# A change to a kernel

A Trainium2 kernel in raw Bass. Each change is traced through the code before it is run; then its result is given, and at the end why.

## The inputs

From the reference program:

~~~python
kernel_name = 'mk_seq_preln_d1_jaxref_r4_48b1ac'
~~~

The reference program's inputs, by name, type and shape:

~~~text
L0_attn_q_x: float32 [16, 512, 256]
L0_attn_ln1_w: float32 [256]
L0_attn_ln1_b: float32 [256]
L0_attn_wq: float32 [256, 256]
L0_attn_bq: float32 [256]
L0_attn_wk: float32 [256, 256]
L0_attn_bk: float32 [256]
L0_attn_wv: float32 [256, 256]
L0_attn_bv: float32 [256]
L0_attn_wo: float32 [256, 256]
L0_attn_bo: float32 [256]
L0_attn_ln2_w: float32 [256]
L0_attn_ln2_b: float32 [256]
L0_attn_fc_w: float32 [256, 1024]
L0_attn_fc_b: float32 [1024]
L0_attn_proj_w: float32 [1024, 256]
L0_attn_proj_b: float32 [256]
L0_ffn_gate_w: float32 [8, 256]
L0_ffn_w_up: float32 [8, 768, 256]
L0_ffn_w_down: float32 [8, 256, 384]
L0_ffn_sg_gate: float32 [384, 256]
L0_ffn_sg_up: float32 [384, 256]
L0_ffn_sg_down: float32 [256, 384]
~~~

## The kernel

This version passes the check below. Parts that the changes do not touch are left out, as marked.

~~~python
from contextlib import ExitStack
import concourse.bass as bass
from concourse import mybir
FP32 = mybir.dt.float32
BF16 = mybir.dt.bfloat16
INT32 = mybir.dt.int32
UINT32 = mybir.dt.uint32
ALU = mybir.AluOpType
ACT = mybir.ActivationFunctionType
AX = mybir.AxisListType
P = 128
TOKENS = 16 * 512
D = 256
KC = D // P
HEADS = 16
HD = D // HEADS
MLP = 4 * D
FCH = MLP // P
EXPERTS = 8
HALF = 384
HCH = HALF // P
TPB = 4
BLOCK = TPB * P
BLOCKS = TOKENS // BLOCK
EPS = 1e-5
SUB = 2
TILE = SUB * P
REGION = TOKENS + TILE
SORTED_TILES = 2 * TOKENS // TILE + EXPERTS - 1
SPARE_TILES = EXPERTS
ROW = D + 4
C_TOK, C_W0, C_W1, C_E0 = D, D + 1, D + 2, D + 3
EXU = KC * 2 * HALF
EXW = EXU + HCH * D
POOL_TILE = 3
SPLIT = 2
POOL_HEADS = 6
RANKS_AT = 5
ORDER = (POOL_TILE, 0, 1, 2)
POOL_STEPS = 14
HH = HEADS * HD
def build(nc, x, wqkv, b_tok, ln1w, ln1b, ln2w, ln2b, wo, fc_w, fc_b, proj_w, gate_w, sg_up, sg_down,
          experts, out):
    ctx = ExitStack()
    with ctx:
        def sb(name, shape, dt=FP32):
            return ctx.enter_context(nc.sbuf_tensor(name, shape, dt))
        def sem(name):
            return ctx.enter_context(nc.semaphore(name))
        x_blk = x.rearrange("(b t p) d -> b p t d", t=TPB, p=P)
        out_blk = out[0:TOKENS, :].rearrange("(b t p) d -> b p t d", t=TPB, p=P)
        rows_sorted = nc.dram_tensor("rows_sorted", [EXPERTS * REGION + SPARE_TILES * TILE, ROW], FP32,
# ... lines 53 to 61 left out
        exp_dn = sb("exp_dn", [P, EXPERTS, EXW - EXU])
# ... lines 63 to 66 left out
        bias_bf = sb("bias_bf", [P, 5 * D], BF16)
        ident = sb("ident", [P, P])
        xin = sb("xin", [P, TPB, D])
        xnT = [sb(f"xnT{j}", [P, KC, P]) for j in range(2)]
        eqk = [sb(f"eqk{j}", [P, 2 * D]) for j in range(2)]
        v_dve = [sb(f"v_dve{j}", [P, HD, HEADS]) for j in range(2)]
        v_pool = sb("v_pool", [P, HEADS, HD])
        fqk_pool = sb("fqk_pool", [P, 2 * D])
        prod = sb("prod", [P, HEADS * HH])
        prod_pool = sb("prod_pool", [P, HEADS * HH])
        qkv = [sb(f"qkv{j}", [P, HEADS, HD]) for j in range(2)]
        s_pool = sb("s_pool", [P, HEADS + POOL_HEADS, HEADS])
# ... lines 79 to 84 left out
        hid = sb("hid", [P, FCH, BLOCK])
        x3T = sb("x3T", [P, KC, BLOCK])
        x1 = [sb(f"x1_{j}", [P, TPB, D]) for j in range(2)]
        rows = [sb(f"rows{j}", [P, TPB, ROW]) for j in range(2)]
        sg_g = sb("sg_g", [P, HCH, BLOCK])
        sg_u = sb("sg_u", [P, HCH, BLOCK])
# ... lines 91 to 93 left out
        rs_a = sb("rs_a", [P, 4, TPB])
# ... lines 95 to 97 left out
        sum_c = sb("sum_c", [P, TPB])
        mean_c = sb("mean_c", [P, TPB])
        square_c = sb("square_c", [P, TPB])
        sq_c = sb("sq_c", [P, TPB])
# ... lines 102 to 107 stand in the diff
        square_a = sb("square_a", [P, TPB])
        act_junk = sb("act_junk", [P, TPB, D], BF16)
        neg_1 = sb("neg_1", [P, 1])
        act_tmp = sb("act_tmp", [P, 4])
# ... lines 112 to 114 left out
        iota_r = sb("iota_r", [P, EXPERTS])
# ... lines 116 to 119 left out
        free_row = sb("free_row", [P, EXPERTS])
# ... lines 121 to 124 left out
        iota_p = sb("iota_p", [P, 1])
# ... lines 126 to 143 left out
        w_row = [piece(SUB) for _ in range(2)]
        tok_i = [piece(SUB).bitcast(INT32) for _ in range(2)]
        w_tmp = piece(3 * SUB)
        meta = piece(SUB * (ROW - D)).rearrange("p (a r) -> p a r", a=SUB)
        yg = [piece_pool(SUB * D) for _ in range(2)]
        tab_first = piece_pool(SORTED_TILES)
# ... lines 150 to 156 stand in the diff
            bank(n) for n in ("p_xT", "p_q0", "p_q1", "p_v", "p_b0", "p_b1", "p_b2", "p_b3"))
        p_qk = (p_q0, p_q1)
        def small(j):
# ... lines 160 to 169 left out
        tail_0, tail_1 = (b[:, D + 64:2 * D] for b in p_qk)
        neg_top = tail_1[:, 0:TPB]
        first2 = tail_1[:, 32:32 + 2 * TPB].rearrange("p (s t) -> p s t", s=2)
        rank = tail_0[:, 48:48 + TPB * EXPERTS].rearrange("p (t e) -> p t e", t=TPB)
# ... lines 174 to 179 stand in the diff
        weights_in = [sem(f"weights_in{j}") for j in range(3)]
        experts_in = sem("experts_in")
        pool_const = sem("pool_const")
        const_ready = sem("const_ready")
        tmp_ready = sem("tmp_ready")
        bias_ready = sem("bias_ready")
        xin_loaded = sem("xin_loaded")
        ln1_sum = sem("ln1_sum")
        ln1_mean = sem("ln1_mean")
        ln1_var = sem("ln1_var")
# ... lines 190 to 194 left out
        xhat_ready = sem("xhat_ready")
# ... lines 196 to 200 left out
        feat_ready = sem("feat_ready")
        pq_free = sem("pq_free")
        pool_v_used = sem("pool_v_used")
        pool_qk_used = sem("pool_qk_used")
        pool_s = sem("pool_s")
        pool_qkv = sem("pool_qkv")
# ... lines 207 to 212 stand in the diff
        a_ready = sem("a_ready")
        wo_psum = sem("wo_psum")
        ln2_var = sem("ln2_var")
# ... lines 216 to 251 left out
        init_stored = sem("init_stored")
# ... lines 253 to 268 left out
        def wait(eng, s, value):
            if not isinstance(value, int) or value > 0:
                eng.wait_ge(s, value)
        def stand_alone(eng):
            eng.sem_inc(waits_passed, 1)
        class Chain:
# ... lines 275 to 279 left out
            def later(self, ins):
                self.n += 1
                ins.then_inc(self.s, 1)
                return self.n
            def reached(self, n):
                self.eng.wait_ge(self.s, self.base + n)
            def sync(self):
                self.eng.wait_ge(self.s, self.base + self.n)
# ... lines 288 to 293 left out
        def announce(eng, ins, s, value):
            ins.then_inc(s, 1)
            eng.wait_ge(s, value)
# ... lines 297 to 309 left out
        def stages(c):
            return (not isinstance(c, int) or c < BLOCKS, not isinstance(c, int) or c < BLOCKS - 1,
                    *(not isinstance(c, int) or s <= c < BLOCKS + s for s in (1, 2, 3)))
        block = ctx.enter_context(nc.Block())
        @block.sync
        def _(sp):
            sp.dma_start(xin[:], x_blk[0]).then_inc(xin_loaded, 16)
# ... lines 317 to 334 stand in the diff
                    wait(sp, x1_read, 2 * (c - 1))
                    sp.dma_start(xres[:], x_blk[bass.ds(c - 1, 1)].rearrange("b p t d -> p (b t) d")
                                 ).then_inc(xres_loaded, 16)
                if more:
                    wait(sp, xT_psum, 4 * (c + 1))
# ... lines 340 to 347 stand in the diff
                wait(sp, out_ready, c - 2)
                sp.dma_start(out_blk[bass.ds(c - 3, 1)].rearrange("b p t d -> p (b t) d"), x1[(j + 1) % 2][:]
                             ).then_inc(out_stored, 16)
            periods(sp, body)
            def load(k, j):
                row = sp.value_load(tab_row[0:1, bass.ds(k, 1)], min_val=0,
                                    max_val=EXPERTS * REGION + (SPARE_TILES - 1) * TILE)
                wait(sp, gT_psum, k - 1)
                wait(sp, xg_meta, k - 1)
                sp.dma_start(xg[j], rows_sorted[bass.ds(row, TILE), :].rearrange("(a p) r -> p a r", p=P)
                             ).then_inc(xg_loaded[j], 16)
            def load_up(k, j):
                e = sp.value_load(tab_ei[0:1, bass.ds(k, 1)], min_val=0, max_val=EXPERTS - 1)
                wait(sp, gu_psum, HCH * (k - 1))
                sp.dma_start(exp_up[j][:], experts[bass.ds(e, 1), :, 0:EXU].rearrange("a p n -> p (a n)")
                             ).then_inc(up_loaded[j], 16)
            sp.wait_ge(pads_at, 1)
            sp.wait_ge(init_stored, 48)
            for e in range(EXPERTS):
                row = sp.value_load(pad_at[0:1, e:e + 1], min_val=0, max_val=EXPERTS * REGION - TILE)
                sp.dma_start(rows_sorted[bass.ds(row, TILE), :],
                             rows_sorted[EXPERTS * REGION:EXPERTS * REGION + TILE, :]).then_inc(pads_stored, 16)
            sp.wait_ge(tables_ready, 1)
            load_up(0, 0)
            load_up(1, 1)
            sp.wait_ge(pads_stored, 16 * EXPERTS)
            sp.wait_ge(scattered, 16 * 2 * TPB * BLOCKS)
# ... lines 375 to 385 left out
            sp.wait_ge(out_stored, 16 * BLOCKS)
            for j in range(2):
                sp.wait_ge(added[j], 16 * SORTED_TILES)
        @block.gpsimd
        def _(pool):
# ... lines 391 to 393 left out
            g.affine_select(out=ident[:], in_=ident[:], compare_op=ALU.not_equal, fill=1.0, base=0,
                            pattern=[[-1, P]], channel_multiplier=1).then_inc(pool_const, 1)
            done(g.memset(ones_bf[:], 1.0))
            g.affine_select(out=before_bf[:], in_=ones_bf[:], compare_op=ALU.is_gt, fill=0.0, base=0,
                            pattern=[[1, P]], channel_multiplier=-1).then_inc(pool_const, 1)
            g.iota(iota_e[:], [[1, EXPERTS]], base=0, channel_multiplier=0,
                   allow_small_or_imprecise_dtypes=True).then_inc(pool_const, 1)
            g.iota(iota_r[:], [[REGION, EXPERTS]], base=0, channel_multiplier=0,
                   allow_small_or_imprecise_dtypes=True).then_inc(pool_const, 1)
            g.iota(tok[:], [[P, TPB]], base=-BLOCK, channel_multiplier=1,
                   allow_small_or_imprecise_dtypes=True).then_inc(pool_const, 1)
            g.iota(iota_p[:], [[0, 1]], base=0, channel_multiplier=1,
                   allow_small_or_imprecise_dtypes=True).then_inc(pool_const, 1)
            def halve_once(at, w, n):
                done(g.tensor_tensor(prod_pool[:, at:at + n * w], prod_pool[:, at:at + n * w],
                                     prod_pool[:, at + n * w:at + 2 * n * w], ALU.add))
            def halve(dst, at=0, first=8):
                w = dst.shape[-1]
                n = first
                while n > 1:
# ... lines 414 to 427 stand in the diff
                return z.rearrange("p h e -> p (h e)")
            def by_head(k):
                return k.rearrange("p (g d) -> p d g", d=HD)
            def heads(c):
                wait(pool, feat_ready, 4 * c + SPLIT + 1)
                own = slice(HEADS, HEADS + POOL_HEADS)
                features = eqk[SPLIT % 2]
# ... lines 435 to 440 left out
            def scatter(c, j):
# ... lines 442 to 444 left out
                for s in range(2):
                    for t in range(TPB):
                        pool.indirect_dma_start(
                            out=rows_sorted[:, :],
                            out_offset=bass.IndirectOffsetOnAxis(
                                ap=slot[:, s * TPB + t:s * TPB + t + 1], axis=0),
                            in_=rows[j % 2][:, t, :], in_offset=None).then_inc(scattered, 16)
# ... lines 452 to 459 stand in the diff
                                          HEADS), pool_qk_used, c + 1)
                if core:
                    wait(pool, attn_ready, c)
                    done(halve(flat(s_pool[:, 0:HEADS, :])))
                if stage_d and stage_c:
                    gate_shared(c)
                if stage_b:
# ... lines 467 to 469 left out
                    pool.dma_start(xres[:].rearrange("p t d -> p (t d)"), xmid[:].rearrange("p t d -> p (t d)"),
                                   accum_op=ALU.add).then_inc(xsum_ready, 16)
# ... lines 472 to 477 left out
                if isinstance(c, int) and c == BLOCKS:
                    g.iota(iota_k, [[1, SORTED_TILES]], base=0, channel_multiplier=0,
                           allow_small_or_imprecise_dtypes=True).then_inc(pool_const, 1)
                    g.iota(iota_w, [[16, SORTED_TILES + 1]], base=0, channel_multiplier=0,
                           allow_small_or_imprecise_dtypes=True).then_inc(pool_const, 1)
            periods(pool, body, done, 2 * POOL_STEPS)
            pool.wait_ge(out_stored, 16 * BLOCKS)
            pool.wait_ge(init_stored, 48)
            pool.wait_ge(tables_ready, 1)
            def add(k, j):
# ... lines 488 to 491 left out
                for a in range(SUB):
                    pool.wait_ge(y_ready, SUB * k + a + 1)
# ... lines 494 to 508 left out
        def _(act):
# ... lines 510 to 518 left out
            def take_qkv(c, u):
                n = 4 * c + u
                wait(act, qkv_psum, n + 1)
                wait(act, feat_ready, n - 1)
                if u == 0:
                    wait(act, share_qk_used, c)
                a.activation(eqk[u % 2][:], p_qk[u % 2][:], ACT.Exp, bias=neg_1[:, 0:1])
                if u == 0:
                    wait(act, pool_v_used, c)
                    ins = a.activation(v_pool[:],
                                       p_v[:, 0:D].rearrange("p (e h) -> p h e", h=HEADS), ACT.Copy)
                else:
# ... lines 531 to 540 stand in the diff
                if i == 0:
                    wait(act, xin_loaded, 16 * (b + 1))
                    wait(act, ln1_scale, TPB * b)
                if i < TPB:
                    a.activation(act_junk[:, i, :], xin[:, i, :], ACT.Copy, accum_out=sum_a[:, i:i + 1]
                                 ).then_inc(ln1_sum, 1)
                    return
                if i == TPB:
                    act.wait_ge(ln1_sum, TPB * (b + 1))
                    a.activation(mean_a[:], sum_a[:], ACT.Copy, scale=-1.0 / D).then_inc(ln1_mean, 1)
                    act.wait_ge(ln1_mean, b + 1)
                t = i - TPB
                a.activation(act_junk[:, t, :], xin[:, t, :], ACT.Square, bias=mean_a[:, t:t + 1],
                             accum_out=square_a[:, t:t + 1]).then_inc(ln1_var, 1)
            def ln1_scales(b):
                act.wait_ge(ln1_var, TPB * (b + 1))
                a.activation(sq_a[:, 0, :], square_a[:], ACT.Ln, bias=eps_1[:, 0:1], scale=1.0 / D).then_inc(ln1_log, 1)
# ... lines 558 to 561 left out
                a.activation(rs_a[:, 0:2], sq_a[:], ACT.Exp, scale=-0.5).then_inc(ln1_std, 1)
                act.wait_ge(ln1_std, b + 1)
                for t in range(TPB):
                    a.activation(rs_a[:, 2:4, t], rs_a[:, 0:2, t], ACT.Copy, scale=mean_a[:, t:t + 1]
                                 ).then_inc(ln1_scale, 1)
            def keep_scales(c):
                act.wait_ge(ln1_scale, TPB * (c + 1))
                wait(act, a_ready, TPB * c)
# ... lines 570 to 576 stand in the diff
                    a.activation(dst[:, k, :], bnk[:], ACT.Copy).then_inc(ready, 1)
            def take_shared(c, parts):
                wait(act, down_psum, c - 2)
                banks = shared_bank if stages(c)[2] else shared_last
                for n in parts:
                    wait(act, up_psum, 2 * HCH * (c - 2) + n + 1)
                    dst, func = ((sg_g, ACT.Silu), (sg_u, ACT.Copy))[n % 2]
                    a.activation(dst[:, n // 2, :], banks[n][:], func).then_inc(up_taken, 1)
# ... lines 585 to 592 left out
            def ln3_scales(c, j, k):
# ... lines 594 to 600 left out
                a.activation(mean_c[:, half], sum_c[:, half], ACT.Copy, scale=-1.0 / D).then_inc(ln3_mean, 1)
# ... lines 602 to 615 left out
            def normed_rows(n, j):
                wait(act, ln3_scale, TPB * n)
                if isinstance(n, int) and n == 1:
                    act.wait_ge(init_stored, 48)
                wait(act, scattered, 16 * 2 * TPB * (n - 2))
                norm(lambda t: rows[j % 2][:, t, 0:D], lambda t: x1[j % 2][:, t, :], rs_c, rows_ready)
            def token_numbers(c, j):
# ... lines 623 to 628 stand in the diff
                    take_pair(bT, c, (p_b0, p_b1), attnT_psum, attnT_ready)
                if core:
                    take_x(c, 3)
                if stage_b:
# ... lines 633 to 657 left out
                if stage_b:
# ... lines 659 to 663 left out
                    for f in range(FCH):
                        wait(act, fc_psum, FCH * (c - 1) + f + 1)
                        a.activation(hid[:, f, :], (p_b2, p_b3)[f % 2][:], ACT.Gelu,
                                     bias=fcb_sb[:, f:f + 1]).then_inc(gelu_ready, 1)
                        if more:
                            ln1_sums(c + 1, f)
                table_exp_ln()
                if stage_c:
                    wait(act, gap_ready, c - 1)
# ... lines 673 to 681 stand in the diff
                if stage_b and (more or not core):
                    ln3_scales(c, j, 0)
                    ln3_scales(c, j, 1)
                if more:
# ... lines 686 to 696 left out
                if core and not more:
                    table_exp_ln()
                    ln3_scales(c, j, 0)
                    ln3_scales(c, j, 1)
# ... lines 701 to 708 stand in the diff
            take_x(0, 0)
            take_x(0, 1)
            take_qkv(0, 0)
# ... lines 712 to 714 left out
            def take_gT(k, j):
                act.wait_ge(gT_psum, k + 1)
                wait(act, gu_psum, HCH * (k - 1))
                a.activation(xgT[j], p_xT[:], ACT.Copy).then_inc(gT_ready, 1)
# ... lines 719 to 749 left out
        def _(dve):
            v = nc.vector
            done = Chain(dve, dve_done)
            def stats(src, mv):
                for t in range(TPB):
                    done.later(v.bn_stats(st6[:, t, :], src(t)))
                averages(mv)
# ... lines 757 to 762 left out
            def scales_b(std, scale, c):
                wait(dve, std, c)
                v.scalar_tensor_tensor(rs_b[:, 1, :], mv_b[:, :, 0], -1.0, rs_b[:, 0, :],
                                                     ALU.mult, ALU.mult).then_inc(scale, 1)
            def features(c, u):
                n = 4 * c + u
                wait(dve, qkv_taken, n + 1)
                y, e = p_qk[u % 2], eqk[u % 2]
                def feature(out, lo, hi):
                    return v.scalar_tensor_tensor(out[:, lo:hi], e[:, lo:hi], 1.0, y[:, lo:hi], ALU.min, ALU.max)
                if u == 0:
                    done.later(feature(fqk_pool, 0, D))
                    swapped, k_e, k_y = (z[:, D:2 * D].rearrange(f"p ({order}) -> p g d", d=HD)
                                         for z, order in ((fqk_pool, "d g"), (e, "g d"), (y, "g d")))
                    v.scalar_tensor_tensor(swapped, k_e, 1.0, k_y, ALU.min, ALU.max).then_inc(feat_ready, 1)
                else:
                    own = own_heads(u) * HD
                    done.later(feature(e, D, 2 * D))
                    if own < D:
                        done.later(feature(e, own, D))
                    feature(y, 0, own).then_inc(feat_ready, 1)
                    dve.wait_ge(feat_ready, n + 1)
            def own_heads(u):
# ... lines 786 to 798 stand in the diff
                    p_qk[u % 2][:, lo * HEADS:hi * HEADS],
                    prod[:, lo * HH:hi * HH].rearrange("p (a d) -> p a d", d=HD), AX.X, ALU.add))
            def totals(u, at):
                done.sync()
                n = own_heads(u)
                done.later(v.tensor_reduce(at, p_qk[u % 2][:, 0:n * HEADS].rearrange("p (h g) -> p h g", h=n),
                                           AX.X, ALU.add))
            def products_2(c, u, free, lo=0, hi=None):
                done.sync()
                hi = own_heads(u) if hi is None else hi
                n = hi - lo
                ins = v.tensor_tensor(
# ... lines 811 to 824 left out
            def guard(at, src=None):
                done.later(v.tensor_scalar(at, at if src is None else src, 1e-6, None, ALU.add))
            def inverse(at):
                done.later(v.reciprocal(at, at))
            def divide(t, lo, src, at):
                n = src.shape[1]
                return v.tensor_tensor(
                    attn[:, t, lo * HD:(lo + n) * HD].rearrange("p (h e) -> p h e", h=n), src,
# ... lines 833 to 838 stand in the diff
                wait(dve, wo_psum, c)
                flat = xmid[:].rearrange("p t d -> p (t d)")
                for k, bnk in enumerate((p_b2, p_b3)):
                    done.later(v.tensor_tensor(flat[:, 512 * k:512 * k + 512],
                                               flat[:, 512 * k:512 * k + 512], bnk[:], ALU.add))
                done.sync()
                stats(lambda t: xmid[:, t, :], mv_b)
                v.tensor_scalar(sq_b[:], mv_b[:, :, 1], 1.0, EPS, ALU.mult, ALU.add).then_inc(ln2_var, 1)
            def residual_2(c, j, k):
# ... lines 848 to 854 left out
                v.tensor_tensor(flat[:, 512 * k:512 * k + 512], res[:, 512 * k:512 * k + 512], (p_b0, p_b1)[k][:],
                                ALU.add).then_inc(x1_read, 1)
            def choose(c, j):
# ... lines 858 to 868 left out
                v.tensor_tensor(gap[:], top_v[:, :, 1], neg_top, ALU.add).then_inc(gap_ready, 1)
# ... lines 870 to 880 left out
            def place(c):
# ... lines 882 to 891 left out
                v.tensor_tensor(free_row[:], free_row[:], p_route[:, RANKS + n:RANKS + n + EXPERTS],
                                              ALU.add).then_inc(ranks_read, 1)
# ... lines 894 to 897 left out
            def weights(c, j):
# ... lines 899 to 902 left out
                v.tensor_tensor(rows[j % 2][:, :, C_W1], gap_e[:], gap_1, ALU.mult).then_inc(slots_ready, 1)
            def finish(c, j):
                wait(dve, down_psum, c - 2)
                flat = x1[(j + 1) % 2][:].rearrange("p t d -> p (t d)")
                done.later(v.tensor_tensor(flat[:, 0:512], flat[:, 0:512], p_b0[:], ALU.add))
                v.tensor_tensor(flat[:, 512:1024], flat[:, 512:1024], p_b1[:], ALU.add).then_inc(out_ready, 1)
            def body(c, j):
# ... lines 910 to 915 stand in the diff
                if core:
                    sums_1(1, 0, half)
                if stage_b:
# ... lines 919 to 974 left out
                if core:
                    wait(dve, pool_s, c + 1)
# ... lines 977 to 980 left out
                if core:
                    products_2(c, 3, True, half, HEADS)
                    if more:
                        wait(dve, pool_qk_used, c + 1)
                        features(c + 1, 0)
                        dve.wait_ge(feat_ready, 4 * c + 5)
# ... lines 987 to 991 left out
                if core:
                    wait(dve, pool_qkv, c + 1)
# ... lines 994 to 999 left out
                    if more:
                        dve.sem_inc(pq_free, 1)
            done(v.memset(neg_1[:], -1.0))
            done(v.memset(eps_1[:], EPS))
            done(v.memset(block_1[:], float(BLOCK)))
# ... lines 1005 to 1016 stand in the diff
                        done(ins)
# ... lines 1018 to 1032 stand in the diff
            def tables():
                announce(dve, v.tensor_scalar(pad_at[:], free_row[:], iota_p[:, 0:1], None, ALU.add), pads_at, 1)
                done(v.tensor_tensor(tiles_f, free_row[:], iota_r[:], ALU.subtract))
                done(v.tensor_scalar(cnt_i, tiles_f, float(TILE - 1), None, ALU.add))
                done(v.tensor_scalar(cnt_i, cnt_i, TILE.bit_length() - 1, None, ALU.arith_shift_right))
# ... lines 1038 to 1043 left out
                dve.wait_ge(pool_const, 8)
# ... lines 1045 to 1060 left out
            def gate_last():
                wait(dve, shared_h, BLOCKS - 1)
                for i in range(HCH):
                    wait(dve, up_taken, 2 * HCH * (BLOCKS - 1) + 2 * (i + 1))
                    ins = v.tensor_tensor(sg_g[:, i, :], sg_g[:, i, :], sg_u[:, i, :], ALU.mult)
# ... lines 1066 to 1072 left out
            def keep_meta(k, j):
                dve.wait_ge(xg_loaded[j], 16 * (k // 2 + 1) if isinstance(k, int) else 8 * (k - j) + 16)
                announce(dve, v.tensor_copy(meta, xg[j][:, :, D:ROW]), xg_meta, k + 1)
            def meta_weights(k, j):
# ... lines 1077 to 1079 left out
                mine, first, second = (w_tmp[:, i * SUB:(i + 1) * SUB] for i in range(3))
# ... lines 1081 to 1085 left out
            def gated(k, j):
                wait(dve, y_psum, k - 1)
                for i in range(HCH):
                    dve.wait_ge(g_act, HCH * k + i + 1)
                    at = slice(i * TILE, (i + 1) * TILE)
# ... lines 1091 to 1103 left out
            tile(SORTED_TILES - 1, 0)
        @block.tensor
        def _(pe):
            t_ = nc.tensor
# ... lines 1108 to 1114 stand in the diff
                                           xin[:, ORDER[u], k * P:(k + 1) * P], ident[:])
                    ins.then_inc(xT_psum, 1)
                else:
                    wait(pe, xnT_ready, n + 1)
                    wait(pe, qkv_taken, n)
                    wait(pe, pq_free, n - 1)
                    parts = ((p_qk[u % 2], 0, 512), (p_v, 512, 768))
                    for bnk, lo, hi in parts:
                        for k in range(KC):
                            t_.matmul(bnk[:, 0:hi - lo], xnT[u % 2][:, k, :], wqkv_sb[:, k, lo:hi],
                                      start=k == 0, stop=False)
                    if isinstance(n, int) and n == 0:
                        pe.wait_ge(bias_ready, 1)
                    for bnk, lo, hi in parts:
                        ins = t_.matmul(bnk[:, 0:hi - lo], ones_bf[:], bias_bf[:, lo:hi],
                                        start=False, stop=True)
                    ins.then_inc(qkv_psum, 1)
            def transpose_block(src, banks, ready, tile_ready=None):
                for t in range(TPB):
                    if tile_ready:
                        tile_ready(t)
                    for k, bnk in enumerate(banks):
                        ins = t_.transpose(bnk[:, t * P:(t + 1) * P], src[:, t, k * P:(k + 1) * P], ident[:])
                        if t == TPB - 1:
                            ins.then_inc(ready, 1)
            def to_tokens(src, chunks, w, banks, bias_at, ready, at_last_chunk=None, between=None,
                          per_bank=False, tiles=range(TPB)):
                for t in tiles:
# ... lines 1143 to 1145 left out
                    for k in range(chunks):
                        if t == 0 and k == chunks - 1 and at_last_chunk:
                            at_last_chunk()
                        ins = t_.matmul(o, src[:, k, t * P:(t + 1) * P], w[:, k, :], start=k == 0,
                                        stop=bias_at is None and k == chunks - 1)
                    if bias_at is not None:
                        ins = t_.matmul(o, ones_bf[:], bias_bf[:, bias_at:bias_at + D], start=False, stop=True)
                    if t % 2 == 1 and (t == TPB - 1 or per_bank):
# ... lines 1154 to 1159 stand in the diff
                    wait(pe, up_taken, 2 * HCH * (c - 3) + 4)
                    transpose_block(attn, (p_b0, p_b1), attnT_psum)
                if core:
                    project_x(c, 3, "T")
                if stage_b:
                    if isinstance(c, int) and c == 1:
                        pe.wait_ge(const_ready, 1)
                        pe.wait_ge(weights_in[1], 16 * 3)
                        pe.wait_ge(weights_in[2], 16 * 3)
# ... lines 1169 to 1223 left out
                if more:
                    project_x(c + 1, 1, "P")
                if stage_c and stage_b:
                    shared_up(c, range(2, 4))
                if more:
                    project_x(c + 1, 2, "T")
                if stage_c and stage_b:
# ... lines 1231 to 1236 stand in the diff
                    wait(pe, ranks_read, c - 2)
                else:
                    wait(pe, xnT_ready, 4 * (c + 1))
                wait(pe, x3T_ready, KC * (c - 1))
                for t in range(TPB):
                    for k in range(KC):
                        at = LOGITS + t * EXPERTS
# ... lines 1244 to 1246 left out
            def shared_up(c, parts=range(2 * HCH)):
                three = stages(c)[2]
                for n in parts:
# ... lines 1250 to 1253 left out
                    lo = (n % 2) * HALF + (n // 2) * P
# ... lines 1255 to 1273 left out
            pe.wait_ge(pool_const, 6)
            pe.wait_ge(weights_in[0], 16 * 7)
# ... lines 1276 to 1285 left out
            def gT(k, j):
                pe.wait_ge(xg_loaded[j], 16 * (k // 2 + 1) if isinstance(k, int) else 8 * (k - j) + 16)
# ... lines 1288 to 1293 left out
            def gate_up(k, j):
                pe.wait_ge(up_loaded[j], 16 * (k // 2 + 1) if isinstance(k, int) else 8 * (k - j) + 16)
                pe.wait_ge(gT_ready, k + 1)
                wait(pe, hg_ready, HCH * (k - 1))
                for i in range(HCH):
                    for part in range(2):
                        for c in range(KC):
                            at = c * 2 * HALF + part * HALF + i * P
# ... lines 1302 to 1305 left out
            def down(k, j, e):
                pe.wait_ge(hg_ready, HCH * (k + 1))
                wait(pe, y_ready, SUB * k)
                for h in range(SUB):
                    for i in range(HCH):
                        at = i * D
# ... lines 1312 to 1378 left out
~~~

## The check

Each version is built for the chip and then run in the instruction-level simulator with its race detector on. The run must end, and the outputs must be finite and agree with the reference within bounds. A version can fail by a data race, a semaphore race, a deadlock, NaN or inf, wrong values, a read of memory that it has not written, or a refusal by the build. The simulator fills memory that was never written with NaN and refuses most reads of bytes that still belong to an earlier tile. The race detector takes semaphore waits and drains, with what follows from them, as order. Queue order serves between TensorE's matmuls and transposes, except in the row-tile case below; on another engine it does not order a compute instruction's write after an earlier compute instruction's read, whatever the distance. It also counts as data races, when nothing orders them, two engines on one PSUM bank and 32-partition quadrant, reads included; two matmuls from different row tiles of one tiling mode into one bank and quadrant; and two Pool instructions in which different Q7 cores both read or both write the same 16 partitions, the cores being counted from each operand's start partition. A wait on an engine's compute instruction covers its earlier compute instructions. Most reads of SBUF or PSUM bytes last written under another tensor's name are refused, padding included.

## Change 1, to the kernel above

~~~diff
--- before.py
+++ after.py
@@ -102,6 +102,8 @@
         rs_c = sb("rs_c", [P, 2, TPB])
         eps_1 = sb("eps_1", [P, 1])
         block_1 = sb("block_1", [P, 1])
+        mv_first = sb("mv_first", [P, TPB, 2])
+        inv_first = sb("inv_first", [P, 4 * HEADS])
         eps_2 = sb("eps_2", [P, 1])
         sum_a = sb("sum_a", [P, TPB])
         mean_a = sb("mean_a", [P, TPB])
@@ -150,7 +152,13 @@
         iota_k = piece_pool(SORTED_TILES)
         iota_w = piece_pool(SORTED_TILES + 1)
         tab_wait = piece_pool(SORTED_TILES + 1).bitcast(INT32)
-        bias_hi = prod_pool[:, 0:5 * D // 2].bitcast(BF16)
+        bias_left, bias_part = (z[:].rearrange("p k n -> p (k n)")[:, lo:lo + 5 * D] for z, lo in ((sg_g, 0), (sg_u, D)))
+        bias_hi = x1[0][:].rearrange("p t d -> p (t d)")[:, 0:5 * D // 2].bitcast(BF16)
+        spare = exp_dn[:].rearrange("p e n -> p (e n)")
+        own_2, share_n = (HEADS - POOL_HEADS) * HH, POOL_HEADS * HH
+        first_at = (None, prod, spare[:, 0:own_2], hid[:].rearrange("p f n -> p (f n)"))
+        first_share = spare[:, own_2:own_2 + share_n]
+        first_v = sg_u[:, 0, 0:D].rearrange("p (e g) -> p e g", e=HD)
         def bank(name):
             return ctx.enter_context(nc.psum_tensor(name, [P, 512], FP32))
         p_xT, p_q0, p_q1, p_v, p_b0, p_b1, p_b2, p_b3 = (
@@ -174,6 +182,7 @@
         gap_1 = tail_0[:, 80:80 + TPB]
         shared_bank = (p_b2, p_b3, p_b0, p_b1, p_b2, p_b3)
         shared_last = (p_b2, p_b3) * HCH
+        den_first = tail_1[:, 64:64 + 4 * HEADS]
         p_route = p_xT[:, D:2 * D]
         LOGITS, RANKS = 0, 2 * TPB * EXPERTS
         gu_banks, y_bank = ((p_q0, p_q1, p_v), (p_b0, p_b1, p_b2)), p_b3
@@ -207,6 +216,10 @@
         share_qk_used = sem("share_qk_used")
         share_v_used = sem("share_v_used")
         attn_ready = sem("attn_ready")
+        first_p = sem("first_p")
+        first_s = sem("first_s")
+        first_pool = sem("first_pool")
+        s_taken = sem("s_taken")
         attnT_psum = sem("attnT_psum")
         attnT_ready = sem("attnT_ready")
         xres_loaded = sem("xres_loaded")
@@ -317,18 +330,19 @@
             for dst, src in ((wqkv_sb, wqkv), (ln_sb[:, 0, :], ln1w), (ln_sb[:, 1, :], ln1b),
                              (ln_sb[:, 2, :], ln2w), (ln_sb[:, 3, :], ln2b), (fcb_sb, fc_b)):
                 sp.dma_start(dst[:] if dst in (wqkv_sb, fcb_sb) else dst, src).then_inc(weights_in[0], 16)
-            sp.dma_start(prod[:, 0:5 * D], b_tok.to_broadcast([P, 5 * D])).then_inc(weights_in[0], 16)
+            sp.dma_start(bias_left, b_tok.to_broadcast([P, 5 * D])).then_inc(weights_in[0], 16)
             for dst, src in ((wo_sb, wo), (fc_sb, fc_w), (proj_sb, proj_w)):
                 sp.dma_start(dst[:], src).then_inc(weights_in[1], 16)
             for dst, src in ((gate_sb, gate_w), (sgup_sb, sg_up), (sgdn_sb, sg_down)):
                 sp.dma_start(dst[:], src).then_inc(weights_in[2], 16)
-            sp.wait_ge(const_ready, 1)
-            spare = rows_sorted[EXPERTS * REGION:, :].rearrange("(j a p) d -> a p j d", a=SUB, p=P)
-            for a in range(SUB):
-                sp.dma_start(spare[a], rows[0][:, a, :].unsqueeze(1).to_broadcast([P, SPARE_TILES, ROW])
+            def store_spares():
+                sp.wait_ge(const_ready, 1)
+                spare_rows = rows_sorted[EXPERTS * REGION:, :].rearrange("(j a p) d -> a p j d", a=SUB, p=P)
+                for a in range(SUB):
+                    sp.dma_start(spare_rows[a], rows[0][:, a, :].unsqueeze(1).to_broadcast([P, SPARE_TILES, ROW])
+                                 ).then_inc(init_stored, 16)
+                sp.dma_start(out[TOKENS:TOKENS + TILE, :].rearrange("(a p) d -> p a d", p=P), rows[0][:, 0:SUB, 0:D]
                              ).then_inc(init_stored, 16)
-            sp.dma_start(out[TOKENS:TOKENS + TILE, :].rearrange("(a p) d -> p a d", p=P), rows[0][:, 0:SUB, 0:D]
-                         ).then_inc(init_stored, 16)
             def body(c, j):
                 core, more, stage_b, stage_c, stage_d = stages(c)
                 if stage_b:
@@ -340,8 +354,11 @@
                     sp.dma_start(xin[:], x_blk[bass.ds(c + 1, 1)].rearrange("b p t d -> p (b t) d")
                                  ).then_inc(xin_loaded, 16)
                 if isinstance(c, int) and c in (1, 2):
+                    sp.wait_ge(attn_ready, 1)
                     for e in range((c - 1) * EXPERTS // 2, c * EXPERTS // 2):
                         sp.dma_start(exp_dn[:, e, :], experts[e, :, EXU:EXW]).then_inc(experts_in, 16)
+                if isinstance(c, int) and c == 1:
+                    store_spares()
                 if stage_d and (core or stage_b):
                     store(c, j)
             def store(c, j):
@@ -414,14 +431,14 @@
                     halve_once(at, w, n)
                     n //= 2
                 return g.tensor_tensor(dst, prod_pool[:, at:at + w], prod_pool[:, at + w:at + 2 * w], ALU.add)
-            def scores(q, k, n):
+            def scores(q, k, n, at=prod_pool):
                 return g.tensor_tensor(
-                    prod_pool[:, 0:n * HH].rearrange("p (d h g) -> p d h g", d=HD, g=HEADS),
+                    at[:, 0:n * HH].rearrange("p (d h g) -> p d h g", d=HD, g=HEADS),
                     q.rearrange("p (h d) -> p d h", d=HD).unsqueeze(3).to_broadcast([P, HD, n, HEADS]),
                     k.unsqueeze(2).to_broadcast([P, HD, n, HEADS]), ALU.mult)
-            def mixed(sc, v, n):
+            def mixed(sc, v, n, at=prod_pool):
                 return g.tensor_tensor(
-                    prod_pool[:, 0:n * HH].rearrange("p (g h e) -> p g h e", g=HEADS, e=HD),
+                    at[:, 0:n * HH].rearrange("p (g h e) -> p g h e", g=HEADS, e=HD),
                     sc.rearrange("p h g -> p g h").unsqueeze(3).to_broadcast([P, HEADS, n, HD]),
                     v.unsqueeze(2).to_broadcast([P, HEADS, n, HD]), ALU.mult)
             def flat(z):
@@ -452,8 +469,27 @@
             def gate_shared(c):
                 wait(pool, up_taken, 2 * HCH * (c - 2))
                 announce(pool, g.tensor_tensor(sg_g[:], sg_g[:], sg_u[:], ALU.mult), shared_h, c - 2)
+            def first_block():
+                own = slice(HEADS, HEADS + POOL_HEADS)
+                features = eqk[SPLIT % 2]
+                wait(pool, feat_ready, 1)
+                announce(pool, scores(fqk_pool[:, 0:D], fqk_pool[:, D:2 * D].rearrange("p (d g) -> p d g", d=HD),
+                                      HEADS), pool_qk_used, 1)
+                wait(pool, feat_ready, SPLIT + 1)
+                announce(pool, scores(features[:, (HEADS - POOL_HEADS) * HD:D], by_head(features[:, D:2 * D]), POOL_HEADS,
+                                      first_share), share_qk_used, 1)
+                wait(pool, s_taken, 1)
+                announce(pool, mixed(s_pool[:, 0:HEADS, :], v_pool[:], HEADS), pool_v_used, 1)
+                wait(pool, s_taken, 2)
+                announce(pool, mixed(s_pool[:, own, :], v_dve[SPLIT % 2][:].rearrange("p e g -> p g e"),
+                                     POOL_HEADS, first_share), share_v_used, 1)
+                pool.sem_inc(pool_s, 1)
+                pool.sem_inc(pool_qkv, 1)
             def body(c, j):
                 core, more, stage_b, stage_c, stage_d = stages(c)
+                if isinstance(c, int) and c == 0:
+                    first_block()
+                    return
                 if core:
                     wait(pool, feat_ready, 4 * c + 1)
                     announce(pool, scores(fqk_pool[:, 0:D], fqk_pool[:, D:2 * D].rearrange("p (d g) -> p d g", d=HD),
@@ -531,10 +567,11 @@
                     wait(act, pq_free, n - 1)
                     if u == SPLIT:
                         wait(act, share_v_used, c)
-                    ins = a.activation(v_dve[u % 2][:].rearrange("p e h -> p (e h)"), p_v[:, 0:D], ACT.Copy)
+                    v_at = first_v if isinstance(n, int) and n == 1 else v_dve[u % 2][:]
+                    ins = a.activation(v_at.rearrange("p e h -> p (e h)"), p_v[:, 0:D], ACT.Copy)
                 ins.then_inc(qkv_taken, 1)
-            def norm(dst, src, scales, ready):
-                for t in range(TPB):
+            def norm(dst, src, scales, ready, order=range(TPB)):
+                for t in order:
                     a.activation(dst(t), src(t), ACT.Identity, bias=scales[:, 1, t:t + 1],
                                  scale=scales[:, 0, t:t + 1]).then_inc(ready, 1)
             def ln1_sums(b, i):
@@ -570,7 +607,7 @@
                 a.activation(a_scale[:], rs_a[:, 0:4:2], ACT.Copy).then_inc(scale_ready, 1)
             def norm_1(b):
                 wait(act, ln1_scale, TPB * (b + 1))
-                norm(lambda t: xin[:, t, :], lambda t: xin[:, t, :], rs_a[:, 1:4:2], xhat_ready)
+                norm(lambda t: xin[:, t, :], lambda t: xin[:, t, :], rs_a[:, 1:4:2], xhat_ready, ORDER)
             def take_pair(dst, n, banks, psum, ready):
                 for k, bnk in enumerate(banks):
                     wait(act, psum, KC * (n - 1) + k + 1)
@@ -623,6 +660,10 @@
                 a.activation(tok[:], tok[:], ACT.Identity, bias=block_1[:, 0:1]).then_inc(tok_moved, 1)
                 act.wait_ge(tok_moved, c - 1)
                 a.activation(rows[j % 2][:, :, C_TOK], tok[:], ACT.Copy).then_inc(tok_written, 1)
+            def take_sums(i, lo, n):
+                act.wait_ge(first_pool, i + 1)
+                a.activation(s_pool[:, lo:lo + n, :].rearrange("p h g -> p (h g)"),
+                             p_b3[:, lo * HEADS:(lo + n) * HEADS], ACT.Copy).then_inc(s_taken, 1)
             def body(c, j):
                 core, more, stage_b, stage_c, stage_d = stages(c)
                 if stage_b:
@@ -673,9 +714,15 @@
                     a.activation(gap_e[:], gap[:], ACT.Exp).then_inc(gap_exp, 1)
                 if core:
                     take_qkv(c, 3)
+                first = isinstance(c, int) and c == 0
+                if first:
+                    take_sums(0, 0, HEADS)
                 if more:
                     ln1_scales(c + 1)
                     norm_1(c + 1)
+                if first:
+                    take_sums(1, HEADS, POOL_HEADS)
+                if more:
                     take_x(c + 1, 0)
                     take_x(c + 1, 1)
                     take_qkv(c + 1, 0)
@@ -701,8 +748,7 @@
             act.wait_ge(pool_const, 3)
             act.wait_ge(tmp_ready, 1)
             table_exp_ln()
-            for i in range(2 * TPB):
-                ln1_sums(0, i)
+            act.wait_ge(ln1_mean, 1)
             ln1_scales(0)
             norm_1(0)
             act.wait_ge(weights_in[0], 16 * 7)
@@ -786,13 +832,15 @@
                 return HEADS - POOL_HEADS if u == SPLIT else HEADS
             def products_1(u):
                 done.sync()
+                done.later(products_qk(u, prod))
+            def products_qk(u, at):
                 n = own_heads(u)
-                done.later(v.tensor_tensor(
-                    prod[:, 0:n * HH].rearrange("p (h g d) -> p h g d", h=n, g=HEADS),
+                return v.tensor_tensor(
+                    at[:, 0:n * HH].rearrange("p (h g d) -> p h g d", h=n, g=HEADS),
                     p_qk[u % 2][:, 0:n * HD].rearrange("p (h d) -> p h d", h=n).unsqueeze(2)
                     .to_broadcast([P, n, HEADS, HD]),
                     eqk[u % 2][:, D:2 * D].rearrange("p (g d) -> p g d", d=HD).unsqueeze(1)
-                    .to_broadcast([P, n, HEADS, HD]), ALU.mult))
+                    .to_broadcast([P, n, HEADS, HD]), ALU.mult)
             def sums_1(u, lo, hi):
                 done.sync()
                 done.later(v.tensor_reduce(
@@ -833,6 +881,52 @@
                     at.unsqueeze(2).to_broadcast([P, n, HD]), ALU.mult)
             def release(c, u):
                 done.sync()
+                dve.sem_inc(pq_free, 1)
+            def first_block():
+                bank = (None, p_b0, p_b1, p_b2)
+                width = [0] + [own_heads(u) * HEADS for u in (1, 2, 3)]
+                at = (None, 0, HEADS, 2 * HEADS - POOL_HEADS, 3 * HEADS - POOL_HEADS)
+                for u in (1, 2, 3):
+                    features(0, u)
+                    done.sync()
+                    announce(dve, products_qk(u, first_at[u]), first_p, u)
+                    if u < 3:
+                        dve.sem_inc(pq_free, 1)
+                for u in (1, 2, 3):
+                    n = own_heads(u)
+                    wait(dve, first_s, u)
+                    s = bank[u][:, 0:width[u]].rearrange("p (h g) -> p h g", h=n)
+                    done(v.tensor_reduce(den_first[:, at[u]:at[u] + n], s, AX.X, ALU.add))
+                    if u == 3:
+                        wait(dve, s_taken, 2)
+                        done(v.tensor_reduce(den_first[:, at[4]:], s_pool[:], AX.X, ALU.add))
+                        done(v.tensor_scalar(den_first, den_first, 1e-6, None, ALU.add))
+                        done(v.reciprocal(inv_first[:], den_first))
+                    v_u = first_v if u == 1 else v_dve[u % 2][:]
+                    announce(dve, v.tensor_tensor(
+                        first_at[u][:, 0:n * HH].rearrange("p (h e g) -> p h e g", h=n, e=HD),
+                        s.unsqueeze(2).to_broadcast([P, n, HD, HEADS]),
+                        v_u.unsqueeze(1).to_broadcast([P, n, HD, HEADS]), ALU.mult), first_p, 3 + u)
+                dve.sem_inc(pq_free, 1)
+                wait(dve, pool_qk_used, 1)
+                features(1, 0)
+                dve.wait_ge(feat_ready, 5)
+                bias_rows(3 * D, 5 * D)
+                constants()
+                for u in (1, 2, 3):
+                    n = own_heads(u)
+                    wait(dve, first_s, 3 + u)
+                    if u == 3:
+                        wait(dve, first_pool, 4)
+                        sums = p_b3[:, 0:(HEADS + POOL_HEADS) * HD].rearrange("p (h e) -> p h e", e=HD)
+                        done.later(divide(POOL_TILE, 0, sums[:, 0:HEADS, :], inv_first[:, at[4]:at[4] + HEADS]))
+                        done.later(divide(1, HEADS - POOL_HEADS, sums[:, HEADS:, :], inv_first[:, at[4] + HEADS:]))
+                    ins = divide(u - 1, 0, bank[u][:, 0:n * HD].rearrange("p (h e) -> p h e", e=HD),
+                                 inv_first[:, at[u]:at[u] + n])
+                    if u < 3:
+                        done.later(ins)
+                done.sync()
+                announce(dve, ins, attn_ready, 1)
                 dve.sem_inc(pq_free, 1)
             def residual_1(c):
                 wait(dve, a_ready, TPB * c)
@@ -910,6 +1004,9 @@
                 core, more, stage_b, stage_c, stage_d = stages(c)
                 half = HEADS // 2
                 den_0, den_1 = den
+                if isinstance(c, int) and c == 0:
+                    first_block()
+                    return
                 if core:
                     features(c, 1)
                     products_1(1)
@@ -1005,12 +1102,13 @@
             done(v.memset(eps_2[:], EPS * EPS))
             announce(dve, v.memset(act_tmp[:], 0.0), tmp_ready, 1)
             dve.wait_ge(pool_const, 4)
-            dve.wait_ge(weights_in[0], 16 * 7)
-            dve.wait_ge(pool_const, 6)
-            done(v.memset(bias_bf[:], 0.0))
-            done(v.tensor_scalar(prod[:, 0:2 * D], prod[:, 0:2 * D], 1.0, None, ALU.add))
-            for lo, hi in ((0, 3 * D), (3 * D, 5 * D)):
-                left, part, high = prod[:, lo:hi], prod[:, 5 * D + lo:5 * D + hi], bias_hi[:, lo:hi]
+            wait(dve, xin_loaded, 16)
+            stats(lambda t: xin[:, t, :], mv_first)
+            v.tensor_scalar(mean_a[:], mv_first[:, :, 0], -1.0, None, ALU.mult).then_inc(ln1_mean, 1)
+            v.tensor_scalar(square_a[:], mv_first[:, :, 1], float(D), None, ALU.mult).then_inc(ln1_var, TPB)
+            dve.sem_inc(ln1_sum, TPB)
+            def bias_rows(lo, hi):
+                left, part, high = bias_left[:, lo:hi], bias_part[:, lo:hi], bias_hi[:, lo:hi]
                 for row in (0, 32, 64):
                     ins = v.tensor_copy(bias_bf[row:row + 1, lo:hi], left[row:row + 1, :])
                     if row < 64:
@@ -1018,15 +1116,18 @@
                         done(v.tensor_copy(high, left))
                         done(v.tensor_copy(part, high))
                         done(v.tensor_tensor(left, left, part, ALU.subtract))
-                if lo == 0:
-                    announce(dve, ins, bias_ready, 1)
-                else:
-                    done(ins)
-            done(v.tensor_copy(free_row[:], iota_r[:]))
-            done(v.memset(rows[0][:, 0:SUB, :], 0.0))
-            done(v.tensor_scalar(rows[0][:, 1, C_TOK:C_TOK + 1], iota_p[:], float(TOKENS + P), None, ALU.add))
-            v.tensor_scalar(rows[0][:, 0, C_TOK:C_TOK + 1], iota_p[:], float(TOKENS), None, ALU.add
-                            ).then_inc(const_ready, 1)
+                announce(dve, ins, bias_ready, 1 if lo == 0 else 2)
+            def constants():
+                done(v.tensor_copy(free_row[:], iota_r[:]))
+                done(v.memset(rows[0][:, 0:SUB, :], 0.0))
+                done(v.tensor_scalar(rows[0][:, 1, C_TOK:C_TOK + 1], iota_p[:], float(TOKENS + P), None, ALU.add))
+                v.tensor_scalar(rows[0][:, 0, C_TOK:C_TOK + 1], iota_p[:], float(TOKENS), None, ALU.add
+                                ).then_inc(const_ready, 1)
+            dve.wait_ge(weights_in[0], 16 * 7)
+            dve.wait_ge(pool_const, 6)
+            done(v.memset(bias_bf[:], 0.0))
+            done(v.tensor_scalar(bias_left[:, 0:2 * D], bias_left[:, 0:2 * D], 1.0, None, ALU.add))
+            bias_rows(0, 3 * D)
             features(0, 0)
             dve.wait_ge(feat_ready, 1)
             dve.sem_inc(pq_free, 1)
@@ -1108,7 +1209,7 @@
             def project_x(c, u, part):
                 n = 4 * c + u
                 if part == "T":
-                    wait(pe, xhat_ready, TPB * (c + 1))
+                    wait(pe, xhat_ready, TPB * c + u + 1)
                     wait(pe, xnT_ready, n)
                     for k in range(KC):
                         ins = t_.transpose(p_xT[:, k * P:(k + 1) * P],
@@ -1154,6 +1255,9 @@
                         ins.then_inc(ready, 1)
             def body(c, j):
                 core, more, stage_b, stage_c, stage_d = stages(c)
+                if isinstance(c, int) and c == 0:
+                    first_block()
+                    return
                 if stage_b:
                     wait(pe, attn_ready, c)
                     wait(pe, x1_read, 2 * (c - 1))
@@ -1231,6 +1335,44 @@
                     shared_up(c, range(4, 2 * HCH))
                 elif stage_c:
                     shared_up(c)
+            def sums_of(out, terms, ready):
+                for i in range(HD):
+                    ins = t_.matmul(out, ident[:], terms[:, i, :], start=i == 0, stop=i == HD - 1)
+                ins.then_inc(ready, 1)
+            def first_block():
+                project_x(0, 3, "T")
+                project_x(0, 2, "P")
+                project_x(0, 3, "P")
+                own, share = HEADS * HEADS, POOL_HEADS * HEADS
+                bank = (None, p_b0, p_b1, p_b2)
+                width = (None, own, own - share, own)
+                def dve_sums(u, phase):
+                    wait(pe, first_p, 3 * phase + u)
+                    sums_of(bank[u][:, 0:width[u]], first_at[u][:, 0:width[u] * HD].rearrange("p (a i) -> p i a", i=HD),
+                            first_s)
+                def pool_sums(at, lo, n):
+                    sums_of(p_b3[:, lo:lo + n], at[:, 0:n * HD].rearrange("p (i a) -> p i a", i=HD), first_pool)
+                dve_sums(1, 0)
+                wait(pe, pool_qk_used, 1)
+                pool_sums(prod_pool, 0, own)
+                dve_sums(2, 0)
+                wait(pe, share_qk_used, 1)
+                wait(pe, s_taken, 1)
+                pool_sums(first_share, own, share)
+                dve_sums(3, 0)
+                project_x(1, 0, "T")
+                project_x(1, 1, "T")
+                project_x(1, 0, "P")
+                dve_sums(1, 1)
+                wait(pe, pool_v_used, 1)
+                wait(pe, s_taken, 2)
+                pool_sums(prod_pool, 0, own)
+                dve_sums(2, 1)
+                wait(pe, share_v_used, 1)
+                pool_sums(first_share, own, share)
+                dve_sums(3, 1)
+                project_x(1, 1, "P")
+                project_x(1, 2, "T")
             def logits(c):
                 if isinstance(c, int):
                     wait(pe, xnT_ready, 4 * min(c + 1, BLOCKS))
~~~

### Trace

**Step 1. The hunks.**
- New SBUF tensors: `mv_first`, `inv_first`.
- Views: `bias_left` in `sg_g`, `bias_part` in `sg_u`, `bias_hi` in `x1[0]`, `first_at` over `prod`, `exp_dn` and `hid`, `first_share` in `exp_dn`, `first_v` in `sg_u`. `den_first` lies in `p_q1`.
- New semaphores: `first_p`, `first_s`, `first_pool`, `s_taken`.
- SP: bias goes to `bias_left`; `store_spares` moves into c=1; the `exp_dn` loads wait on `attn_ready`.
- Pool: `scores` and `mixed` take a destination; `first_block` replaces body 0.
- ACT: `first_v` for n=1, norm in `ORDER`, `take_sums`, and block 0 statistics come from DVE.
- DVE: `products_qk`, `first_block`, `mv_first` statistics, `bias_rows`, `constants`.
- PE: per-tile `xhat_ready`, `sums_of`, `first_block`.

**Step 2. Do the borrowed areas fit?** HH = 256. `own_2` = 10·256 = 2560 and `share_n` = 1536, so 4096 of the 6144 elements of `exp_dn` are used. `hid` holds 8·512 = 4096 = 16·256. `bias_part` covers 256..1536 of the 1536 in `sg_u`, and `first_v` covers 0..256, so the two are disjoint. `den_first` needs 16+10+16+22 = 64 columns, and `at[4]` = 42 with 22 columns fills it. All fit.

**Step 3. Are the operands legal?** The Trainium skill says a VectorE instruction may take at most one tensor input from PSUM. `products_qk` pairs `p_qk` with `eqk`; the phase-1 product pairs a bank with `v_u`; `divide` pairs a bank with `inv_first`, which is why the reciprocal goes to SBUF. The 256-column fp32 matmuls stay within one bank. On `then_inc(ln1_var, TPB)`, the printed lines show no rule that refuses an increment of 4, and the verdict does not lean on it.

**Step 4. Block 0 statistics.** Could ACT read `square_a` early? `ln1_scales(0)` opens with `act.wait_ge(ln1_var, TPB * (b + 1))`, 4, which DVE adds on writing `square_a`; `mean_a` comes with `ln1_mean` 1. The in-place norm of `xin` follows that wait, after DVE's reads.

**Step 5. Bank p_b3.** PE writes columns 0:256, and `first_pool` becomes 1. ACT copies them and `s_taken` becomes 1. PE runs `wait(pe, s_taken, 1)` before columns 256:352, so ACT's read and PE's write do not meet in the bank. The second pair waits on `s_taken` 2, and DVE reads after `first_pool` 4. Each accumulation group is complete before the next start clears the bank's bits.

**Step 6. Banks p_b0..p_b2 and p_q1.** PE's phase 1 for u waits on `first_p` 3+u, set by the product that read the bank's phase 0. `den_first` is written after all three `features` calls. `project_x(1, 1, "P")`, n=5, overwrites `p_q1` after `pq_free` 4. The increments are 1 before the bodies, 2 and 3 after u=1 and u=2, then 4 after the reciprocal. That line closes it.

**Step 7. eqk and v_dve.** `take_qkv(1, 0)` overwrites `eqk[0]`. Its `qkv_psum` 5 follows `project_x(1, 0, "P")`, which waited on `pq_free` 3, after product u=2. `share_qk_used` 1 covers Pool. For `v_dve[1]`, n=5 waits on `pq_free` 4, after the u=3 phase-1 product.

**Step 8. Is there a cycle of waits?** ACT's `take_sums(0)` needs `first_pool` 1, hence `first_p` 1 and `pool_qk_used` 1, neither of which needs later ACT work. `take_sums(1)` needs `first_p` 2 and `share_qk_used` 1, available after `qkv_taken` 3. PE's `project_x(1, 0, "T")` needs `xhat_ready` 5, from `norm_1(1)`, which precedes `take_sums(1)`. `project_x(1, 1, "P")` needs `qkv_taken` 5; `take_qkv(1, 0)` needs `pool_v_used` 1, which needs only `s_taken` 1. No cycle appears.

**Step 9. prod, exp_dn, hid after block 0.** DVE waits on `first_s` 4..6 and `first_pool` 4 before `attn_ready` 1. `exp_dn` loads carry `sp.wait_ge(attn_ready, 1)`. DVE's next write of `prod` follows its own waits. `hid` is written downstream of the attention result.

**Step 10. prod_pool after block 0.** In block 0 it is written by `scores`, read by PE (`first_pool` 1), rewritten by `mixed` after `s_taken` 1, then read by PE's second `pool_sums(prod_pool, 0, own)` (`first_pool` 3). Who next writes it? Pool's body 1 has `wait(pool, feat_ready, 4 * c + 1)`, which is 5, then `announce(pool, scores(fqk_pool[:, 0:D], ...` into `prod_pool`. Formerly Pool itself consumed `prod_pool`; now PE does, and this wait was not altered.

**Step 11. Does feat_ready 5 imply that PE has read?** The fifth increment is in DVE's `features(1, 0)`. Before it DVE waits on `first_s` 1, 2, 3, `s_taken` 2, `pool_qk_used` 1 and `qkv_taken` 5. Its waits on `first_s` 4 and on `wait(dve, first_pool, 4)` come after. `qkv_taken` 5 comes from ACT, which waited on `qkv_psum` 5 from `project_x(1, 0, "P")`. In PE's order that is followed by `dve_sums(1, 1)` and only then by `pool_sums(prod_pool, 0, own)`. Every PE point in the chain is therefore earlier than the read.

**Step 12. Can another Pool wait cover it?** In `first_block` Pool waits on `feat_ready` 1 and 3, `s_taken` 1 and 2, and its own four announcements. `s_taken` 2 needs `first_pool` 2, the score sums, not the third group. Pool's `wait(pool, attn_ready, c)` comes after the `scores` write. `first_pool` is a new name, and its printed waits are only on ACT (1, 2) and DVE (4). `periods` is left out, so only printed waits are counted.

**Step 13. Remaining places.** `constants()` and the second `bias_rows` precede `attn_ready` 1, and PE waits on `attn_ready` before body 1 uses the later bias. `bias_hi` in `x1[0]` is written and read by DVE with `done`. `store_spares` retains its `const_ready` wait.

**Step 14. Finding.** Pool's block-1 `scores` write to `prod_pool` is unordered with PE's phase-1 read of the same 4096 elements. The Trainium skill's architecture page says the engines run in parallel and synchronize only through semaphores. The missing edge exists on every schedule, so a detector that goes by waits should report it whatever the timing. Stale or mixed sums would be secondary. The forecast is a data race on `prod_pool`.

Verdict before the run: it fails with a data race (chance of passing: 6 in 100).

### Result

The version failed with a data race.

~~~text
RaceCondition: Single-core race (core 0)
READ(prod_pool) without proper synchronization with prior op WRITE(prod_pool) which is Pool instruction #18, but this READ is only synchronized with Pool instructions through #16.
Prior Instruction I-515 :  PL TensorTensor wait:S[feat_ready]>=5 out=[dt.float32@prod_pool_set:[[4096, 128], [1, 4096]]] in=[dt.float32@fqk_pool_set:[[512, 128], [1, 16], [16, 16], [0, 16]], dt.float32@fqk_pool_set+256:[[512, 128], [16, 16], [0, 16], [1, 16]]] op=AluOpType.mult  update:S[pool_qk_used]++1
Current Instruction I-5861 :  PE Matmult wait:S[s_taken]>=2 out=[dt.float32@p_b3_set:[[512, 128], [1, 256]]] in=[dt.float32@prod_pool_set:[[4096, 128], [1, 256]], dt.float32@ident_set:[[128, 128], [1, 128]]] start_tensor_calc=True stop_tensor_calc=False tile_size=(128, 128) tile_position=(0, 0) 
~~~

## Trying a fix

Steps 10 to 12 found it. I-515 is Pool's block-1 `scores`, Pool #18, behind `feat_ready` 5. I-5861 is PE's second `pool_sums(prod_pool, 0, own)`, into `p_b3` columns 0:256, ordered only through Pool #16. Pool needs a wait on `first_pool` 3.

~~~diff
--- before.py
+++ after.py
@@ -486,4 +486,5 @@
                 pool.sem_inc(pool_s, 1)
                 pool.sem_inc(pool_qkv, 1)
+                wait(pool, first_pool, 3)
             def body(c, j):
                 core, more, stage_b, stage_c, stage_d = stages(c)
~~~

The third increment rides on the last matmul that reads `prod_pool` in block 0, so every later Pool write follows it. It needs `s_taken` 2, `pool_v_used` 1 and `first_p` 4, none of which needs Pool work beyond the new wait, so no cycle arises. The fourth increment comes later from PE and is harmless. `prod`, `hid` and `exp_dn` already have their orders. What remains is a hidden second fault in the left-out lines. Chance of passing: 85 in 100.

The patched version passed the check.

The run confirms that the wait closes the race and exposes no second fault; it was not run on a chip. The patch cures the fault without over-ordering: it holds Pool's block-1 `scores` only until PE has finished the `first_pool` 3 group, the last that reads `prod_pool` in block 0. Both `sem_inc` lines stand before the wait, so `pool_s` and `pool_qkv` are not held back.

## Why change 1 failed

The rule that decides is the check's: semaphore waits and drains, with what follows from them, give order between engines, and a wait that is met by a signal given before a read does not show that the read has finished. The Trainium skill agrees that engines run in parallel and synchronize only through semaphores. Before the change Pool itself summed `prod_pool`, under its own completion waits. A chip could be harmed: Pool may overwrite the products while PE still sums them.

The trace in hindsight. The forecast was right, in kind and in place. Steps 10 to 12 and 14 decided it, and they hold.

Step 8 says that `pool_v_used` 1 "needs only `s_taken` 1", which is too narrow: in Pool's order `wait(pool, feat_ready, SPLIT + 1)` and the announced share scores come first. Neither needs `take_qkv(1, 0)`, so the conclusion of no cycle stands.

Step 12 rested on the left-out `periods`, and said so; the message bears it out. The passing run of the patched version settles step 3's `ln1_var` increment of 4 and step 8's deadlock question for the build and simulator only.

To carry over. When a buffer's consumer moves to another engine, as here from Pool to PE, check that the producer's next write is ordered after the new consumer's last read: some wait ahead of the write must be one that can be met only after that read, whether it is a wait already there or a new one.
